# A change to a kernel

A Trainium2 kernel in raw Bass. Each change is traced through the code before it is run; then its result is given, and at the end why.

## The inputs

From the reference program:

~~~python
kernel_name = 'mk_flamingo_gated_d4_seqx_r8_5ed4c8'
~~~

The reference program's inputs, by name, type and shape:

~~~text
x: float32 [16, 128, 256]
ctx_2048: float32 [16, 128, 256]
g_xattn: float32 [4]
g_ffn: float32 [4]
L0_xattn_time_decay: float32 [256]
L0_xattn_time_first: float32 [256]
L0_ffn_input2: float32 [256, 256]
L0_ffn_scale: float32 []
L0_ffn_scale1: float32 []
L1_xattn_Wh: float32 [2, 128, 128]
L1_xattn_wg_w: float32 [256, 256]
L1_xattn_wo_w: float32 [256, 256]
L1_xattn_gn_gamma: float32 [256]
L1_xattn_gn_beta: float32 [256]
L1_ffn_gate_w: float32 [256, 32]
L1_ffn_wg: float32 [32, 256, 96]
L1_ffn_wu: float32 [32, 256, 96]
L1_ffn_wd: float32 [32, 96, 256]
L1_ffn_sg: float32 [256, 192]
L1_ffn_su: float32 [256, 192]
L1_ffn_sd: float32 [192, 256]
L2_ffn_gate_w: float32 [704, 256]
L2_ffn_up_w: float32 [704, 256]
L2_ffn_down_w: float32 [256, 704]
L2_ffn_gate_s: float32 [704]
L2_ffn_up_s: float32 [704]
L2_ffn_down_s: float32 [256]
L3_ffn_gate_w: float32 [1024, 256]
L3_ffn_gate_b: float32 [1024]
L3_ffn_val_w: float32 [1024, 256]
L3_ffn_val_b: float32 [1024]
L3_ffn_out_w: float32 [256, 1024]
L3_ffn_out_b: float32 [256]
~~~

## The kernel

This version passes the check below. Parts that the changes do not touch are left out, as marked.

~~~python
from contextlib import ExitStack
import concourse.bass as bass
from concourse import mybir
B, T, C = 16, 128, 256
P = 128
CH = C // P
GB = 4
NG = B // GB
W = GB * T
EPS = 1e-5
GN_EPS = 1e-3
F32 = mybir.dt.float32
# ... lines 13 to 19 left out
    def __init__(self, eng, sem, base=0, guard=None):
        self.eng, self.sem, self.base, self.guard, self.n = eng, sem, base, guard, 0
# ... lines 22 to 57 left out
    def sem(self, name):
        s = self.ctx.enter_context(self.nc.semaphore(f"{self.name}_{name}"))
        self.sems.append(s.num)
        return s
    def sb(self, name, shape, dt=F32):
        return self.ctx.enter_context(self.nc.sbuf_tensor(f"{self.name}_{name}", shape, dt))
# ... lines 64 to 67 left out
    def __init__(self, ph, stats, eps, scale=1.0):
        self.stats, self.eps, self.scale = stats, eps, scale
# ... lines 70 to 72 left out
        self.chain = ph.sem("norm_chain")
# ... lines 74 to 87 left out
        for _ in range(3):
# ... lines 89 to 101 left out
def load_phase(nc, ctx, a, g):
    ph = Phase(nc, ctx, "load")
    loaded = ph.sem("loaded")
# ... lines 105 to 124 left out
def wkv_phase(nc, ctx, a, g):
    ph = Phase(nc, ctx, "wkv")
# ... lines 127 to 137 left out
    sb = ph.sb("sb", [P, 2, CH, W])
    y = ph.sb("y", [P, 2, CH, W])
    psk = [ph.ps(f"k{i}", [P, CH, W]) for i in range(2)]
    psy = [ph.ps(f"y{i}", [P, GB, C]) for i in range(2)]
# ... lines 142 to 153 left out
    x_done = ph.sem("x_done")
    chain = ph.sem("chain")
# ... lines 156 to 249 left out
def fp8_phase(nc, ctx, a, g):
    ph = Phase(nc, ctx, "fp8")
# ... lines 252 to 255 left out
    scales = ph.sb("scales", [P, 2])
# ... lines 257 to 263 left out
    psy = [ph.ps(f"y{i}", [P, GB, C]) for i in range(2)]
    w_loaded = ph.sem("w_loaded")
    setup = ph.sem("setup")
    chain = ph.sem("chain")
# ... lines 268 to 272 left out
    x_done = ph.sem("x_done")
# ... lines 274 to 279 left out
    with nc.Block() as block:
# ... lines 281 to 285 left out
        def _(dve):
# ... lines 287 to 295 left out
            with dve.Fori(0, NG // 2) as j:
# ... lines 297 to 302 left out
                for k in range(2):
                    dve.wait_ge(y_ready, 2 * j + k + 1)
                    for i in range(GB):
# ... lines 306 to 308 left out
                        nc.vector.bn_stats(g.stats[:, b], g.x[:, b]).then_inc(x_done, 1)
            dve.wait_ge(x_done, B)
        @block.scalar
        def _(act):
            with act.Fori(0, NG // 2) as j:
                for k in range(2):
                    act.wait_ge(qt_made, 2 * j + k + 1)
                    nc.scalar.copy(qt[:, k], psq[k][:]).then_inc(qt_ready, 1)
# ... lines 317 to 334 left out
RH = 2
def retention_scores_phase(nc, ctx, a, g):
    ph = Phase(nc, ctx, "scores")
    norm = Norm(ph, g.stats, EPS)
    wh = ph.sb("wh", [P, RH, P])
# ... lines 340 to 343 left out
    xt = ph.sb("xt", [P, CH, W])
# ... lines 345 to 365 left out
    chain = ph.sem("chain")
    c_dram = a["ctx_t"].rearrange("h p (n w) -> n p h w", w=W)
    with nc.Block() as block:
        @block.sync
        def _(sp):
            sp.dma_start(wh[:], a["ret_wh"]).then_inc(w_loaded, 16)
# ... lines 372 to 398 left out
        def _(act):
            with act.Fori(0, NG) as n:
                act.wait_ge(xt_made, n + 1)
                nc.scalar.copy(xt[:], ps_a[:]).then_inc(xt_ready, 1)
                act.wait_ge(q_made, n + 1)
                nc.scalar.copy(qt[:], ps_b[:]).then_inc(q_ready, 1)
# ... lines 405 to 409 left out
        def _(pe):
            pe.wait_ge(w_loaded, 48)
            def group(j, k, first, last):
# ... lines 413 to 432 left out
                wide = ps_c[:].rearrange("p a b -> p (a b)")
# ... lines 434 to 445 left out
                wide = ps_b[:].rearrange("p a b -> p (a b)")
# ... lines 447 to 455 left out
def retention_out_phase(nc, ctx, a, g):
    ph = Phase(nc, ctx, "ret")
# ... lines 458 to 475 left out
    x_done = ph.sem("x_done")
    chain = ph.sem("chain")
# ... lines 478 to 480 left out
    with nc.Block() as block:
# ... lines 482 to 487 left out
        def _(act):
            with act.Fori(0, NG // 2) as j:
                for k in range(2):
                    act.wait_ge(o_made, 2 * j + k + 1)
                    dst = o[:, bass.ds((2 * j + k) * GB, GB)].rearrange("p b (h c) -> p h b c", h=RH)
                    nc.scalar.copy(dst, pso[k][:]).then_inc(o_ready, 1)
            with act.Fori(0, NG // 2) as j:
                for k in range(2):
                    act.wait_ge(yt_made, 2 * j + k + 1)
                    nc.scalar.copy(yt[:, k], pso[k][:].rearrange("p h b c -> p h (b c)")).then_inc(yt_ready, 1)
        @block.vector
        def _(dve):
# ... lines 500 to 506 left out
            with dve.Fori(0, NG // 2) as j:
                step = Steps(dve, chain, per * j)
                for k in range(2):
# ... lines 510 to 513 left out
                    step(nc.vector.tensor_tensor(yn[:, k], yn[:, k], over_batches(beta), ALU.add))
                    nc.vector.tensor_tensor(yn[:, k], yn[:, k], g.w[:, bass.ds(n * GB, GB)], ALU.mult).then_inc(
                        y_ready, 1)
                for k in range(2):
                    n = 2 * j + k
                    dve.wait_ge(z_ready, n + 1)
                    for i in range(GB):
                        b = n * GB + i
                        step(nc.vector.scalar_tensor_tensor(g.x[:, b], psz[k][:, i], g.gates[:, 1:2], g.x[:, b],
                                                            ALU.mult, ALU.add))
                        nc.vector.bn_stats(g.stats[:, b], g.x[:, b]).then_inc(x_done, 1)
            dve.wait_ge(x_done, B)
        @block.tensor
        def _(pe):
            for n in range(NG):
                if n >= 2:
                    pe.wait_ge(o_ready, n - 1)
                for h in range(RH):
                    ins = nc.tensor.matmul(pso[n % 2][:, h], g.at[:, h], g.v[:, n * GB:(n + 1) * GB, h * P:(h + 1) * P],
# ... lines 533 to 536 left out
            with pe.Fori(0, NG // 2) as j:
# ... lines 538 to 552 left out
def retention_phase(nc, ctx, a, g):
    ph = Phase(nc, ctx, "keep")
    g.v = ph.sb("v", [P, B, C])
    g.w = ph.sb("w", [P, B, C])
    g.at = ph.sb("at", [P, RH, T])
# ... lines 558 to 562 left out
NE, TOP, FE, FS = 32, 6, 96, 192
CR = 2 * (NE + 1)
PADS = 8
def split_norm(nc, ctx, a, g, name, router):
    ph = Phase(nc, ctx, name)
    norm = Norm(ph, g.stats, EPS)
    xn = ph.sb("xn", [P, 2, GB, C])
    xt = ph.sb("xt", [P, 2, CH, W])
    psx = [ph.ps(f"x{i}", [P, CH, W]) for i in range(2)]
# ... lines 572 to 574 left out
    high_ready = ph.sem("high_ready")
    low_ready = ph.sem("low_ready")
    if router:
# ... lines 578 to 584 left out
        parts = ph.sb("parts", [P, 2, GB, CR])
        psl = [ph.ps(f"l{i}", [P, GB, NE]) for i in range(2)]
        psc = [ph.ps(f"c{i}", [P, W]) for i in range(2)]
# ... lines 588 to 595 left out
        chain = ph.sem("chain")
        per = 2 * (GB + 3 + 1 + GB + 4 + 1)
    with nc.Block() as block:
# ... lines 599 to 603 left out
        def _(dve):
            norm.on_vector(nc, dve)
            if router:
# ... lines 607 to 610 left out
                nc.vector.memset(parts[:, :, :, CR - 1:CR], 0.0).then_inc(pads_ready, 1)
                dve.wait_ge(pads_ready, 4)
            with dve.Fori(0, NG // 2) as j:
# ... lines 614 to 617 left out
                if router:
                    step = Steps(dve, chain, per * j)
                    for k in range(2):
                        dve.wait_ge(scores_ready, 2 * j + k + 1)
                        for i in range(GB):
                            dve.sem_inc(passed, 1)
                            step(nc.vector.max(top[:, i], scores[:, k, i, 0:NE]))
                        step(nc.vector.tensor_reduce(total[:], top[:, :, 0:TOP], AX.X, ALU.add))
                        step(nc.vector.tensor_scalar(total[:], total[:], 1e-20, None, ALU.add))
                        step(nc.vector.reciprocal(total[:], total[:]))
                        step(nc.vector.tensor_copy(top[:, :, TOP:8], scores[:, k, :, NE:NE + 2]))
                        for i in range(GB):
                            dve.sem_inc(passed, 1)
# ... lines 631 to 634 left out
                        step(nc.vector.tensor_tensor(comb[:], comb[:], total[:].to_broadcast([P, GB, NE]), ALU.mult))
                        step(nc.vector.tensor_copy(comb_high[:], comb[:]))
                        step(nc.vector.tensor_copy(parts[:, k, :, 0:NE], comb_high[:]))
                        nc.vector.tensor_tensor(parts[:, k, :, NE + 1:2 * NE + 1], comb[:], comb_high[:],
                                                ALU.subtract).then_inc(parts_ready, 1)
        @block.scalar
        def _(act):
            with act.Fori(0, NG // 2) as j:
                for k in range(2):
                    n = 2 * j + k
                    act.wait_ge(xt_made, n + 1)
                    nc.scalar.copy(xt[:, k], psx[k][:]).then_inc(xt_ready, 1)
                    act.wait_ge(xt_ready, n + 1)
                    nc.scalar.copy(g.xh[:, :, bass.ds(n * W, W)], xt[:, k]).then_inc(high_ready, 1)
                if router:
# ... lines 650 to 653 left out
                    for k in range(2):
                        n = 2 * j + k
                        act.wait_ge(comb_made, n + 1)
                        nc.scalar.copy(g.cbt[:, bass.ds(n * W, W)], psc[k][0:CR, :]).then_inc(comb_ready, 1)
            act.wait_ge(high_ready, NG)
            if router:
                act.wait_ge(comb_ready, NG)
        @block.gpsimd
        def _(pool):
            with pool.Fori(0, NG // 2) as j:
                for k in range(2):
                    n = 2 * j + k
                    pool.wait_ge(high_ready, n + 1)
                    for h in range(CH):
                        nc.gpsimd.tensor_tensor(g.xl[:, h, bass.ds(n * W, W)], xt[:, k, h],
                                                g.xh[:, h, bass.ds(n * W, W)], ALU.subtract).then_inc(low_ready, 1)
            pool.wait_ge(low_ready, CH * NG)
        @block.tensor
        def _(pe):
            if router:
                pe.wait_ge(w_loaded, 16)
            with pe.Fori(0, NG // 2) as j:
                for k in range(2):
                    for i in range(GB):
                        pe.wait_ge(xn_ready, (2 * j + k) * GB + i + 1)
                        for h in range(CH):
                            ins = nc.tensor.transpose(psx[k][:, h, i * T:(i + 1) * T],
                                                      xn[:, k, i, h * P:(h + 1) * P], g.ident[:])
                    ins.then_inc(xt_made, 1)
                if router:
                    for k in range(2):
                        pe.wait_ge(xt_ready, 2 * j + k + 1)
                        for i in range(GB):
                            for h in range(CH):
                                ins = nc.tensor.matmul(psl[k][:, i], xt[:, k, h, i * T:(i + 1) * T], gate_w[:, h],
                                                       start=(h == 0), stop=(h == CH - 1))
                        ins.then_inc(logits_ready, 1)
                    for k in range(2):
                        pe.wait_ge(parts_ready, 2 * j + k + 1)
                        for i in range(GB):
                            ins = nc.tensor.transpose(psc[k][0:CR, i * T:(i + 1) * T], parts[:, k, i], g.ident[:])
# ... lines 695 to 718 stand in the diff
    hid_ready = ph.sem("hid_ready")
    hid_h_ready = ph.sem("hid_h_ready")
    hid_l_ready = ph.sem("hid_l_ready")
    down_done = ph.sem("down_done")
# ... lines 723 to 734 stand in the diff
        down = ph.sb("down", [P, C])
        scaled = ph.sb("scaled", [P, GB, C])
# ... lines 737 to 823 stand in the diff
                            u = starts[grp] + t
# ... lines 825 to 892 stand in the diff
    g.xl = ph.sb("xl", [P, CH, TOK], F32R)
    g.cbt = ph.sb("cbt", [CR, TOK], F32R)
    with ExitStack() as inner:
        split_norm(nc, inner, a, g, "router", True)
    with ExitStack() as inner:
        gated_ffn(nc, inner, a, g, "moe", [6, 6, 6, 4, 4], "moe_w", 5, combine="moe_sel")
def swiglu_phase(nc, ctx, a, g):
    ph = Phase(nc, ctx, "swi")
    g.xh = ph.sb("xh", [P, CH, TOK], F32R)
    g.xl = ph.sb("xl", [P, CH, TOK], F32R)
    with ExitStack() as inner:
        split_norm(nc, inner, a, g, "swi_norm", False)
    with ExitStack() as inner:
        gated_ffn(nc, inner, a, g, "ffn", [6], "swi_w", 6, scales=("swi_unit", "swi_down"))
HT = 8
BLK = 32
NBLK = P // BLK
NGRP = T // BLK
MAXROW = 3 * HT
SB = C // BLK
VC = (NBLK + 1) * 2 * HT
NS = 2 * NGRP
ON_VECTOR = (3, 7)
def channel_attention_phase(nc, ctx, a, g):
    ph = Phase(nc, ctx, "ca")
    norm = Norm(ph, g.stats, EPS)
    rstd_s = ph.sb("rstd_s", [P, B])
    sel_raw = ph.sb("sel_raw", [P, 2, NGRP, P])
    sel = ph.sb("sel", [P, 2, NGRP, P], F32R)
    spread = ph.sb("spread", [P, 2, C], F32R)
    pick = ph.sb("pick", [P, 2])
    kin = ph.sb("kin", [P, 2, NGRP, C])
    khi = ph.sb("khi", [P, NGRP, C], F32R)
    kst = ph.sb("kst", [P, 2, NGRP, C], F32R)
    kbd = [ph.sb(f"kbd{i}", [P, NGRP, NBLK, C], F32R) for i in range(2)]
    vin = ph.sb("vin", [P, 2, HT, SB * NGRP])
    vparts = ph.sb("vparts", [P, 2, 2, HT, SB * NGRP], F32R)
    vbd = [ph.sb(f"vbd{i}", [P, NBLK + 1, 2, HT, SB * NGRP], F32R) for i in range(2)]
# ... lines 931 to 942 left out
    at = ph.sb("at", [P, 2 * NGRP, NBLK, HT])
# ... lines 944 to 955 left out
    chain = ph.sem("chain")
# ... lines 957 to 970 left out
    high_ready = ph.sem("high_ready")
    low_ready = {True: ph.sem("low_by_vector"), False: ph.sem("low_by_pool")}
# ... lines 973 to 977 left out
    x_done = ph.sem("x_done")
# ... lines 979 to 982 left out
    def wait_low(eng, b, n):
        if n < 0:
            b, n = b - 1, n + NS
        if within(b):
            mine = n in ON_VECTOR
            same = [t for t in range(NS) if (t in ON_VECTOR) == mine]
            eng.wait_ge(low_ready[mine], len(same) * b + same.index(n) + 1)
    def take_low(eng, engine, b, n):
        mine = n in ON_VECTOR
        eng.wait_ge(high_ready, NS * b + n + 1)
        wait(eng, av_done, NS * b + n + 1 - BUFS)
        engine.tensor_tensor(prob_l[:, n % BUFS], prob[:, n % BUFS], prob_h[:, n % BUFS],
                             ALU.subtract).then_inc(low_ready[mine], 1)
    with nc.Block() as block:
        @block.sync
        def _(sp):
            sp.dma_start(sel_raw[:], a["ca_sel"]).then_inc(const_loaded, 16)
# ... lines 1000 to 1003 left out
            def body(b, k):
                other = (k + 1) % 2
                if within(b + 3):
                    wait(sp, kst_ready, b + 2)
                    sp.sem_inc(passed, 1)
                    wait(sp, vparts_ready, b + 2)
                    sp.sem_inc(passed, 1)
                    load(b + 3, other)
                def block_k(pair):
                    sp.wait_ge(kst_ready, b + 3)
                    sp.sem_inc(passed, 1)
                    wait(sp, s_made, NS * b + 4 * pair + 4)
                    sp.sem_inc(passed, 1)
                    for m in range(NBLK):
                        rows, grps = slice(BLK * m, BLK * (m + 1)), slice(2 * pair, 2 * pair + 2)
                        sp.dma_start(kbd[k][rows, grps, m].bitcast(F32), kst[rows, k, grps].bitcast(F32)).then_inc(kbd_ready[k][pair], 16)
                if within(b + 2):
                    block_k(0)
                if within(b + 1):
                    sp.wait_ge(vparts_ready, b + 2)
                    wait(sp, av_done, NS * (b - 1) + NS)
                    for m in range(NBLK):
                        rows = slice(BLK * m, BLK * (m + 1))
                        sp.dma_start(vbd[other][rows, m].bitcast(F32), vparts[rows, other].bitcast(F32)).then_inc(vbd_ready[other], 16)
                if within(b + 2):
                    block_k(1)
            body(-3, 1)
            sp.wait_ge(zeros_ready, 2 * (2 + NBLK))
            pipeline(sp, -2, B, B, 1, 3, body)
        @block.gpsimd
        def _(pool):
# ... lines 1035 to 1041 left out
            def body(b, k):
                for n in range(NS):
                    if within(b) and n not in ON_VECTOR:
                        take_low(pool, nc.gpsimd, b, n)
                    if n == 0 and within(b + 2):
                        pool.wait_ge(k_loaded[k], 16 * (b + 2 - k) + 32)
                        wait(pool, kst_ready, b + 2)
                        pool.sem_inc(passed, 1)
                        nc.gpsimd.tensor_scalar(khi[:], kin[:, k], pick[:, 1:2], 1.0, ALU.mult, ALU.mult).then_inc(
                            khi_ready, 1)
                    if n == 1 and within(b + 2):
                        if not isinstance(b, int) or b >= 0:
                            pool.wait_ge(vbd_ready[k], 32 * (b - k) + 64)
                        pool.sem_inc(passed, 1)
                        nc.gpsimd.tensor_scalar(vparts[:, k, 0], vin[:, k], 1.0, 0.0, ALU.mult, ALU.add).then_inc(
                            pool_chain, 1)
                        pool.wait_ge(pool_chain, b + 3)
                        nc.gpsimd.tensor_tensor(vparts[:, k, 1], vin[:, k], vparts[:, k, 0], ALU.subtract).then_inc(
                            vparts_ready, 1)
            pipeline(pool, -2, B, B, 1, 2, body)
        @block.vector
        def _(dve):
# ... lines 1064 to 1067 left out
            step(nc.vector.tensor_copy(sel[:], sel_raw[:]))
# ... lines 1069 to 1072 left out
            nc.vector.engine_nop().then_inc(const_ready, 1)
            def body(b, k):
                step = Steps(dve, chain, NDVE * (b + 2))
# ... lines 1076 to 1082 left out
                def add_max(batch, i, pair):
                    dve.wait_ge(rows_made, 2 * batch + pair + 1)
                    grps = slice(2 * pair, 2 * pair + 2)
                    nc.vector.tensor_tensor(qs_max[i][:, grps].rearrange("p g c -> p (g c)"), psq[:, pair],
                                            qs[i][:, grps].rearrange("p g c -> p (g c)"),
                                            ALU.add).then_inc(qm_ready, 1)
                def stack_k():
# ... lines 1090 to 1093 left out
                    nc.vector.scalar_tensor_tensor(kst[:, k], kin[:, k], pick[:, 0:1], khi[:], ALU.mult,
                                                   ALU.add).then_inc(kst_ready, 1)
                def make_q():
# ... lines 1097 to 1101 left out
                    nc.vector.tensor_tensor(ql[:], q[:], qh[:], ALU.subtract).then_inc(q_ready, 1)
# ... lines 1103 to 1111 left out
                def residual():
                    n = b - 2
                    dve.wait_ge(xt_made, b - 1)
                    nc.vector.scalar_tensor_tensor(g.x[:, n], psq[:, 1, 0:C], g.gates[:, 2:3], g.x[:, n], ALU.mult,
                                                   ALU.add).then_inc(x_done, 1)
# ... lines 1117 to 1137 left out
                if step.n < NDVE:
                    dve.sem_inc(chain, NDVE - step.n)
            pipeline(dve, -2, B + 1, B, 2, 2, body)
            dve.wait_ge(x_done, B)
            row_stats(nc, dve, g, stats_done)
        @block.scalar
        def _(act):
            def body(b, k):
                def evacuate(pair):
                    act.wait_ge(av_done, NS * (b - 1) + 4 * pair + 4)
                    if not isinstance(b, int) or b >= 2:
                        act.wait_ge(ot_made, b - 1)
                    nc.scalar.copy(osb[:, 2 * pair:2 * pair + 2], pso[0:VC, 2 * pair:2 * pair + 2]).then_inc(
                        o_ready, 1)
                for n in range(NS):
                    if within(b):
                        act.wait_ge(s_made, NS * b + n + 1)
                        wait_low(act, b, n - BUFS)
                        nc.scalar.activation(prob[:, n % BUFS], pss[:], ACT.Exp).then_inc(prob_ready, 1)
                    if n == 5 and within(b + 2):
                        act.wait_ge(qs_made, b + 3)
                        nc.scalar.copy(qs[k][:].rearrange("p g c -> p (g c)"),
                                       psq[:].rearrange("p a b -> p (a b)")).then_inc(qs_ready, 1)
                    if within(b):
                        act.wait_ge(prob_ready, NS * b + n + 1)
                        wait(act, av_done, NS * b + n + 1 - BUFS)
                        nc.scalar.copy(prob_h[:, n % BUFS], prob[:, n % BUFS]).then_inc(high_ready, 1)
                    if n in (0, 2) and within(b - 1):
                        evacuate(n // 2)
            pipeline(act, -2, B, B, 2, 2, body)
        @block.tensor
        def _(pe):
            pe.wait_ge(const_ready, 1)
            def body(b, k):
                other = (k + 1) % 2
                def stack_q():
                    pe.wait_ge(q_ready, b + 3)
                    wait(pe, qm_ready, 2 * (b + 1) + 1)
                    wait(pe, x_done, b - 1)
                    for grp in range(NGRP):
                        dst = psq[:, grp // 2, (grp % 2) * C:(grp % 2 + 1) * C]
# ... lines 1179 to 1181 left out
                def max_rows(batch, pair):
                    pe.wait_ge(max_done, NS * batch + 4 * pair + 4)
                    for grp in (2 * pair, 2 * pair + 1):
                        dst = psq[:, pair, (grp % 2) * C:(grp % 2 + 1) * C]
# ... lines 1186 to 1227 left out
                def transpose_sums():
# ... lines 1229 to 1231 left out
                    wait(pe, x_done, b - 1)
                    pe.sem_inc(passed, 1)
# ... lines 1234 to 1244 left out
                for n in range(NS):
# ... lines 1246 to 1251 left out
                    if n == 6 and within(b + 1):
                        if within(b + 2):
                            pe.wait_ge(qs_ready, b + 3)
                        wait(pe, x_done, b - 1)
# ... lines 1256 to 1271 left out
HH = P // HC
QH = HH // 2
NQ = HEADS // QH
def causal_attention_phase(nc, ctx, a, g):
    ph = Phase(nc, ctx, "causal")
# ... lines 1277 to 1320 left out
    x_done = ph.sem("x_done")
    chain = ph.sem("chain")
    NDVE = 2
    with nc.Block() as block:
        @block.sync
        def _(sp):
# ... lines 1327 to 1329 left out
            def body(b, k):
                wait(sp, kz_steps, HH * (b - 1))
                sp.sem_inc(passed, 1)
                wait(sp, vz_steps, CH * (b - 1))
                sp.sem_inc(passed, 1)
                sp.dma_start(kin[:, k], k_dram[b]).then_inc(kv_loaded[k], 16)
                sp.dma_start(vin[:, k], a["ctx"][b]).then_inc(kv_loaded[k], 16)
            pipeline(sp, 0, B - 1, B, 2, 0, body)
        @block.gpsimd
        def _(pool):
            pool.wait_ge(const_loaded, 32)
            pool.wait_ge(const_ready, 1)
            def body(b, k):
                other = (k + 1) % 2
                if within(b + 1):
                    wait(pool, av_done, NQ * b)
                    pool.sem_inc(passed, 1)
                    for h in range(CH):
                        cols = vz[other][:, h * HH:(h + 1) * HH].rearrange("p i c -> p (i c)")
                        diag = bass.AP(cols.tensor, cols.offset, [list(cols.ap[0]), [P + HC, HH], [1, HC]])
                        nc.gpsimd.tensor_scalar(
                            diag, vin[:, other, h * P:(h + 1) * P].rearrange("p (i c) -> p i c", c=HC), 1.0, 0.0,
                            ALU.mult, ALU.add).then_inc(vz_steps, 1)
                if within(b + 2):
                    pool.wait_ge(kv_loaded[k], 16 * (b + 2 - k) + 32)
                    wait(pool, s_made, CH * (b + 1))
                    pool.sem_inc(passed, 1)
                    for i in range(HH):
                        nc.gpsimd.tensor_scalar(kz[k][:, :, i], kin[:, k], hmask[:, i:i + 1], 1.0, ALU.mult,
                                                ALU.mult).then_inc(kz_steps, 1)
            pipeline(pool, -2, B, B, 1, 2, body)
        @block.vector
        def _(dve):
# ... lines 1363 to 1370 left out
            def body(b, k):
# ... lines 1372 to 1411 left out
        def _(act):
            def body(b, k):
                other = (k + 1) % 2
                def exponential(h):
                    n = CH * (b + 1) + h
                    act.wait_ge(s_ready, n + 1)
                    wait(act, pt_made, NQ * (b - 1) + 2 * h + 2)
                    wait(act, total_done, CH * (b - 1) + h + 1)
                    nc.scalar.activation(prob[other][:, h * HH:(h + 1) * HH], s[:, h], ACT.Exp).then_inc(prob_ready, 1)
                def transposed(u):
                    act.wait_ge(pt_made, NQ * b + u + 1)
                    wait(act, av_done, NQ * (b - 1) + u + 1)
                    nc.scalar.copy(pt[:, u * QH:(u + 1) * QH], psp[u % 2][:]).then_inc(pt_ready, 1)
                if within(b - 1):
                    act.wait_ge(av_done, NQ * b)
                    wait(act, xt_made, b - 1)
                    nc.scalar.copy(ot[:], pso[:]).then_inc(ot_ready, 1)
                for h in range(CH):
                    if within(b):
                        transposed(2 * h)
                        transposed(2 * h + 1)
                    if h == 1 and within(b + 2):
                        act.wait_ge(qt_made, b + 3)
                        nc.scalar.copy(qt[k][:], psq[:].rearrange("p (h t) -> p h t", t=T)).then_inc(qt_ready, 1)
                    if within(b + 1):
                        exponential(h)
            pipeline(act, -2, B, B, 2, 2, body)
        @block.tensor
        def _(pe):
            pe.wait_ge(const_ready, 1)
            def body(b, k):
                other = (k + 1) % 2
                def scores(h):
# ... lines 1445 to 1448 left out
                    for m in range(2):
                        dst = pss[h][:, 4 * m:4 * m + 4]
# ... lines 1451 to 1496 left out
HID = 4 * C
HB = HID // P
MAGIC_ROUND = 1.5 * 2.0 ** 23
def bit_phase(nc, ctx, a, g):
    ph = Phase(nc, ctx, "bit")
    norm = Norm(ph, g.stats, EPS)
    names = ("bit_gate_w", "bit_val_w", "bit_out_w")
    wide = CH * HID
# ... lines 1505 to 1521 left out
    hid = ph.sb("hid", [P, 2, HID])
# ... lines 1523 to 1538 left out
    chain = ph.sem("chain")
# ... lines 1540 to 1554 left out
    hid_ready = ph.sem("hid_ready")
    NDVE = 15
    with nc.Block() as block:
# ... lines 1558 to 1575 left out
        def _(dve):
# ... lines 1577 to 1592 left out
            def quantise(step, src, tmp, dst, n, k):
                m, inv, scale = (sx[:, k, 4 * n + i:4 * n + i + 1] for i in range(3))
# ... lines 1595 to 1600 left out
            def body(b, k):
# ... lines 1602 to 1628 left out
        def _(act):
            def body(b, k):
                other = (k + 1) % 2
                if within(b):
                    act.wait_ge(gv_made, b + 1)
                    act.wait_ge(sx_ready, b + 1)
                    wait(act, hid_ready, b - 1)
                    nc.scalar.activation(val[:, k], ps_v[:], ACT.Copy, scale=sx[:, k, 3:4]).then_inc(val_ready, 1)
                    act.wait_ge(pre_ready, b + 1)
                    nc.scalar.activation(act_g[:, k], pre[:, k], ACT.Silu).then_inc(silu_ready, 1)
                if within(b - 1):
                    act.wait_ge(ht_made, b)
                    wait(act, y_made, b - 2)
                    nc.scalar.copy(qht[:, other], ps_t[:]).then_inc(ht_ready, 1)
                if within(b + 2):
                    act.wait_ge(qt_made, b + 3)
                    wait(act, gv_made, b + 1)
                    nc.scalar.copy(qxt[:, k], ps_q[:]).then_inc(qt_ready, 1)
            pipeline(act, -2, B, B, 3, 2, body)
        @block.gpsimd
        def _(pool):
            pool.wait_ge(b_loaded, 48)
            def body(b, k):
                pool.wait_ge(val_ready, b + 1)
                nc.gpsimd.tensor_tensor(val[:, k], val[:, k], bias[1][:], ALU.add).then_inc(biased, 1)
                pool.wait_ge(silu_ready, b + 1)
                pool.wait_ge(biased, b + 1)
                wait(pool, h_ready, b - 1)
                nc.gpsimd.tensor_tensor(hid[:, k], act_g[:, k], val[:, k], ALU.mult).then_inc(hid_ready, 1)
            pipeline(pool, 0, B - 1, B, 2, 0, body)
        @block.tensor
        def _(pe):
# ... lines 1661 to 1667 left out
            def body(b, k):
                other = (k + 1) % 2
                if within(b + 1):
# ... lines 1671 to 1673 left out
                    for dst, w in ((ps_g, gate_w), (ps_v, val_w)):
                        for m in range(2):
                            cols = slice(m * HID // 2, (m + 1) * HID // 2)
# ... lines 1677 to 1701 left out
    ph = Phase(nc, ctx, "store")
# ... lines 1703 to 1721 left out
        g.gates = whole.sb("gates", [P, 8])
# ... lines 1723 to 1727 left out
def lay_out(x, ctx_2048, g_xattn, g_ffn, **w):
# ... lines 1729 to 1749 left out
    idx = np.arange(T)
# ... lines 1751 to 1755 left out
    def gated(gate, up, down, tiles):
        out = np.zeros((tiles, P, 3 * C), np.float32)
        for n, m in enumerate((gate, up)):
            wide = np.zeros((C, tiles * P), np.float32)
# ... lines 1760 to 1768 left out
    tiles = -(-units // P)
# ... lines 1770 to 1777 left out
    tiles = -(-inter // P)
    a["swi_w"] = gated(np.asarray(w["L2_ffn_gate_w"]).T, np.asarray(w["L2_ffn_up_w"]).T,
                       np.asarray(w["L2_ffn_down_w"]).T, tiles)
    unit = np.zeros((2, tiles * P), np.float32)
# ... lines 1782 to 1792 left out
    sel = np.zeros((P, 2, NGRP, NBLK, BLK // HT, HT), np.float32)
    for grp in range(NGRP):
# ... lines 1795 to 1799 left out
    part = np.arange(P) % BLK // HT
# ... lines 1801 to 1824 left out
~~~

## The check

Each version is built for the chip and then run in the instruction-level simulator with its race detector on. The run must end, and the outputs must be finite and agree with the reference within bounds. A version can fail by a data race, a semaphore race, a deadlock, NaN or inf, wrong values, a read of memory that it has not written, or a refusal by the build. The simulator fills memory that was never written with NaN and refuses most reads of bytes that still belong to an earlier tile.

## Change 1, to the kernel above

~~~diff
--- before.py
+++ after.py
@@ -695,24 +695,27 @@
                         ins.then_inc(comb_made, 1)
                 pe.wait_ge(low_ready, 2 * CH * j + 2 * CH)
 def gated_ffn(nc, ctx, a, g, name, groups, weights, gate, combine=None, scales=None):
+    assert all(n % 2 == 0 for n in groups) and sorted(groups, reverse=True) == list(groups)
     ph = Phase(nc, ctx, name)
     most = max(groups)
+    tiles = sum(groups)
     raw = ph.sb("raw", [P, most, 3 * C])
     high = [ph.sb(f"high{i}", [P, most, 3 * C], F32R) for i in range(min(2, len(groups)))]
     low = [ph.sb(f"low{i}", [P, most, 3 * C], F32R) for i in range(min(2, len(groups)))]
     silu = ph.sb("silu", [P, 2, W])
     prod = ph.sb("prod", [P, 2, W])
     hid = ph.sb("hid", [P, 2, W])
-    hid_h = ph.sb("hid_h", [P, 3, W], F32R)
-    hid_l = ph.sb("hid_l", [P, 3, W], F32R)
+    hid_h = ph.sb("hid_h", [P, 2, W], F32R)
+    hid_l = ph.sb("hid_l", [P, 2, W], F32R)
     psg = [ph.ps(f"g{i}", [P, W]) for i in range(2)]
     psu = [ph.ps(f"u{i}", [P, W]) for i in range(2)]
     psy = ph.ps("y", [P, GB * C])
+    tile_loaded = [ph.sem(f"tile_loaded{t}") for t in range(groups[0])]
     loaded = ph.sem("loaded")
     small_loaded = ph.sem("small_loaded")
+    small_ready = ph.sem("small_ready")
     high_ready = ph.sem("high_ready")
     low_ready = ph.sem("low_ready")
-    small_ready = ph.sem("small_ready")
     gu_made = ph.sem("gu_made")
     silu_ready = ph.sem("silu_ready")
     prod_ready = ph.sem("prod_ready")
@@ -723,12 +726,10 @@
     x_done = ph.sem("x_done")
     stats_done = ph.sem("stats_done")
     chain = ph.sem("chain")
-    tiles = sum(groups)
     if combine:
-        sel_raw = ph.sb("sel_raw", [CR, most * P])
+        sel_raw = ph.sb("sel_raw", [CR, tiles * P])
         sel = ph.sb("sel", [CR, tiles * P], F32R)
         psc = [ph.ps(f"c{i}", [P, W]) for i in range(2)]
-        sel_chain = ph.sem("sel_chain")
     if scales:
         unit = ph.sb("unit", [P, 2, tiles])
         down_in = ph.sb("down_in", [P, C])
@@ -737,87 +738,112 @@
     CHUNKS = TOK // W
     starts = [sum(groups[:i]) for i in range(len(groups))]
     counts = [CHUNKS * s for s in starts]
+    pieces = [0] + [groups[0] + (CHUNKS - 1) * sum(groups[1:i]) for i in range(1, len(groups))]
+    SMALLS = 2 if scales else 1
+    AHEAD = 2
+    def done(idx):
+        return AHEAD + idx + 1
     with nc.Block() as block:
         @block.sync
         def _(sp):
-            if scales:
-                sp.dma_start(unit[:], a[scales[0]]).then_inc(small_loaded, 16)
-                sp.dma_start(down_in[:], a[scales[1]]).then_inc(small_loaded, 16)
             for grp, n in enumerate(groups):
-                if combine:
-                    if grp:
-                        sp.wait_ge(small_ready, grp)
-                    sp.dma_start(sel_raw[:, 0:n * P], a[combine][:, starts[grp] * P:(starts[grp] + n) * P]).then_inc(
-                        small_loaded, 16)
                 if grp:
-                    sp.wait_ge(low_ready, grp)
-                sp.dma_start(raw[:, 0:n], a[weights][starts[grp]:starts[grp] + n].rearrange("n p w -> p n w")).then_inc(
-                    loaded, 16)
-        def split_high(act, grp):
-            n = groups[grp]
-            act.wait_ge(loaded, 16 * (grp + 1))
-            if grp >= 2:
-                act.wait_ge(down_done, 1 + counts[grp - 1])
-            nc.scalar.copy(high[grp % 2][:, 0:n], raw[:, 0:n]).then_inc(high_ready, 1)
-        def split_low(pool, grp):
-            n = groups[grp]
-            pool.wait_ge(high_ready, grp + 1)
-            if grp >= 2:
-                pool.wait_ge(down_done, 1 + counts[grp - 1])
-            nc.gpsimd.tensor_tensor(low[grp % 2][:, 0:n], raw[:, 0:n], high[grp % 2][:, 0:n], ALU.subtract).then_inc(
-                low_ready, 1)
+                    sp.wait_ge(low_ready, pieces[grp])
+                    src = a[weights][starts[grp]:starts[grp] + n].rearrange("n p w -> p n w")
+                    sp.dma_start(raw[:, 0:n], src).then_inc(loaded, 16)
+                else:
+                    for t in range(n):
+                        sp.dma_start(raw[:, t], a[weights][t]).then_inc(tile_loaded[t], 16)
+                if grp == 0 and combine:
+                    sp.dma_start(sel_raw[:], a[combine]).then_inc(small_loaded, 16)
+                if grp == 0 and scales:
+                    sp.dma_start(unit[:], a[scales[0]]).then_inc(small_loaded, 16)
+                    sp.dma_start(down_in[:], a[scales[1]]).then_inc(small_loaded, 16)
+        def piece(grp, c, t):
+            cols = bass.ds((c - 1) * C, C)
+            n = groups[grp + 1]
+            into = (grp + 1) % 2
+            return [x[:, t, cols] for x in (raw, high[into], low[into])], pieces[grp + 1] + (c - 1) * n + t
+        def over_chunks(eng, grp, body, peel):
+            if peel == 0:
+                body(0)
+            with eng.Fori(1 if peel == 0 else 0, CHUNKS if peel == 0 else CHUNKS - 1) as c:
+                body(c)
+            if peel:
+                body(CHUNKS - 1)
         @block.scalar
         def _(act):
-            split_high(act, 0)
+            for t in range(groups[0]):
+                act.wait_ge(tile_loaded[t], 16)
+                nc.scalar.copy(high[0][:, t], raw[:, t]).then_inc(high_ready, 1)
             for grp, n in enumerate(groups):
-                if grp + 1 < len(groups):
-                    split_high(act, grp + 1)
-                with act.Fori(0, CHUNKS) as c:
+                def body(c):
                     for t in range(n):
                         idx = counts[grp] + n * c + t
                         act.wait_ge(gu_made, idx + 1)
-                        act.wait_ge(prod_ready, 1 + idx - 1 if t >= 2 else 1 + counts[grp] + n * c)
-                        kw = {"scale": unit[:, 0, starts[grp] + t:starts[grp] + t + 1]} if scales else {}
+                        act.wait_ge(prod_ready, done(idx - 2))
+                        u = starts[grp] + t
+                        kw = {"scale": unit[:, 0, u:u + 1]} if scales else {}
                         nc.scalar.activation(silu[:, t % 2], psg[t % 2][:], ACT.Silu, **kw).then_inc(silu_ready, 1)
-                        act.wait_ge(hid_ready, idx + 1)
-                        act.wait_ge(down_done, 1 + idx - 2 if t >= 3 else 1 + counts[grp] + n * c)
-                        nc.scalar.copy(hid_h[:, t % 3], hid[:, t % 2]).then_inc(hid_h_ready, 1)
+                        if grp + 1 < len(groups) and not isinstance(c, int) and t < groups[grp + 1]:
+                            (src, dst, _), before = piece(grp, c, t)
+                            act.wait_ge(loaded, 16 * (grp + 1))
+                            act.wait_ge(down_done, done(counts[grp] - 1))
+                            nc.scalar.copy(dst, src).then_inc(high_ready, 1)
+                        act.wait_ge(hid_ready, done(idx))
+                        act.wait_ge(down_done, done(idx - 2))
+                        nc.scalar.copy(hid_h[:, t % 2], hid[:, t % 2]).then_inc(hid_h_ready, 1)
+                over_chunks(act, grp, body, 0)
         @block.gpsimd
         def _(pool):
-            split_low(pool, 0)
             for grp, n in enumerate(groups):
-                if grp + 1 < len(groups):
-                    split_low(pool, grp + 1)
-                with pool.Fori(0, CHUNKS) as c:
+                def body(c):
                     for t in range(n):
                         idx = counts[grp] + n * c + t
                         pool.wait_ge(hid_h_ready, idx + 1)
-                        nc.gpsimd.tensor_tensor(hid_l[:, t % 3], hid[:, t % 2], hid_h[:, t % 3],
+                        nc.gpsimd.tensor_tensor(hid_l[:, t % 2], hid[:, t % 2], hid_h[:, t % 2],
                                                 ALU.subtract).then_inc(hid_l_ready, 1)
+                        if grp + 1 < len(groups) and not isinstance(c, int) and t < groups[grp + 1]:
+                            (src, part, dst), before = piece(grp, c, t)
+                            pool.wait_ge(high_ready, before + 1)
+                            nc.gpsimd.tensor_tensor(dst, src, part, ALU.subtract).then_inc(low_ready, 1)
+                over_chunks(pool, grp, body, 0)
         @block.vector
         def _(dve):
-            nc.vector.engine_nop().then_inc(prod_ready, 1)
-            nc.vector.engine_nop().then_inc(x_done, 1)
-            nc.vector.engine_nop().then_inc(hid_l_ready, 1)
+            for sem in (prod_ready, hid_ready, hid_l_ready, x_done):
+                dve.sem_inc(sem, AHEAD)
+            dve.wait_ge(small_loaded, 16 * SMALLS)
             if scales:
-                dve.wait_ge(small_loaded, 32)
                 nc.vector.tensor_scalar(down[:], down_in[:], g.gates[:, gate:gate + 1], None, ALU.mult).then_inc(
                     small_ready, 1)
                 dve.wait_ge(small_ready, 1)
+            for t in range(groups[0]):
+                dve.wait_ge(high_ready, t + 1)
+                nc.vector.tensor_tensor(low[0][:, t], raw[:, t], high[0][:, t], ALU.subtract).then_inc(low_ready, 1)
+                if combine and t == 0:
+                    nc.vector.tensor_copy(sel[:], sel_raw[:]).then_inc(small_ready, 1)
+            def residual(grp, c):
+                dve.wait_ge(down_done, done(counts[grp] + groups[grp] * (c + 1) - 1))
+                xs = g.x[:, bass.ds(c * GB, GB)]
+                ys = psy[:].rearrange("p (b c) -> p b c", c=C)
+                if scales:
+                    wide = down[:].rearrange("p (o c) -> p o c", o=1).to_broadcast([P, GB, C])
+                    nc.vector.tensor_tensor(scaled[:], ys, wide, ALU.mult).then_inc(chain, 1)
+                    dve.wait_ge(chain, CHUNKS * grp + c + 1)
+                    nc.vector.tensor_tensor(xs, scaled[:], xs, ALU.add).then_inc(x_done, 1)
+                else:
+                    nc.vector.scalar_tensor_tensor(xs, ys, g.gates[:, gate:gate + 1], xs, ALU.mult,
+                                                   ALU.add).then_inc(x_done, 1)
             for grp, n in enumerate(groups):
-                if combine:
-                    dve.wait_ge(small_loaded, 16 * (grp + 1))
-                    nc.vector.tensor_copy(sel[:, starts[grp] * P:(starts[grp] + n) * P], sel_raw[:, 0:n * P]).then_inc(
-                        small_ready, 1)
-                with dve.Fori(0, CHUNKS) as c:
+                def body(c):
                     for t in range(n):
                         idx = counts[grp] + n * c + t
                         dve.wait_ge(silu_ready, idx + 1)
-                        dve.wait_ge(hid_l_ready, 1 + idx - 1 if t >= 2 else 1 + counts[grp] + n * c)
+                        dve.wait_ge(hid_l_ready, done(idx - 2))
                         if combine:
                             nc.vector.tensor_tensor(prod[:, t % 2], silu[:, t % 2], psu[t % 2][:], ALU.mult).then_inc(
                                 prod_ready, 1)
-                            dve.wait_ge(prod_ready, 1 + idx + 1)
+                            dve.wait_ge(prod_ready, done(idx))
                             nc.vector.tensor_tensor(hid[:, t % 2], prod[:, t % 2], psc[t % 2][:], ALU.mult).then_inc(
                                 hid_ready, 1)
                         else:
@@ -825,68 +851,67 @@
                             nc.vector.scalar_tensor_tensor(hid[:, t % 2], psu[t % 2][:], unit[:, 1, u:u + 1],
                                                            silu[:, t % 2], ALU.mult, ALU.mult).then_inc(hid_ready, 1)
                             nc.vector.engine_nop().then_inc(prod_ready, 1)
-                    dve.wait_ge(down_done, 1 + counts[grp] + n * c + n)
-                    xs = g.x[:, bass.ds(c * GB, GB)]
-                    ys = psy[:].rearrange("p (b c) -> p b c", c=C)
-                    if scales:
-                        wide = down[:].rearrange("p (o c) -> p o c", o=1).to_broadcast([P, GB, C])
-                        nc.vector.tensor_tensor(scaled[:], ys, wide, ALU.mult).then_inc(chain, 1)
-                        dve.wait_ge(chain, CHUNKS * grp + c + 1)
-                        nc.vector.tensor_tensor(xs, scaled[:], xs, ALU.add).then_inc(x_done, 1)
-                    else:
-                        nc.vector.scalar_tensor_tensor(xs, ys, g.gates[:, gate:gate + 1], xs, ALU.mult,
-                                                       ALU.add).then_inc(x_done, 1)
-            dve.wait_ge(x_done, 1 + CHUNKS * len(groups))
+                        if t == 0:
+                            if not isinstance(c, int):
+                                residual(grp, c - 1)
+                            elif grp:
+                                residual(grp - 1, CHUNKS - 1)
+                over_chunks(dve, grp, body, 0)
+            residual(len(groups) - 1, CHUNKS - 1)
+            dve.wait_ge(x_done, AHEAD + CHUNKS * len(groups))
             row_stats(nc, dve, g, stats_done)
         @block.tensor
         def _(pe):
-            pe.sem_inc(down_done, 1)
+            pe.sem_inc(down_done, AHEAD)
+            pe.wait_ge(small_ready, 1)
+            def up(grp, c, t):
+                n, wh, wl = groups[grp], high[grp % 2], low[grp % 2]
+                idx = counts[grp] + n * c + t
+                pe.wait_ge(hid_ready, done(idx - 2))
+                if grp == 0:
+                    pe.wait_ge(low_ready, t + 1)
+                else:
+                    pe.wait_ge(low_ready, pieces[grp] + (CHUNKS - 2) * n + t + 1)
+                cols = bass.ds(c * W, W)
+                for dst, off in ((psg[t % 2], 0), (psu[t % 2], C)):
+                    m = 0
+                    for h in range(CH):
+                        at = slice(off + h * P, off + (h + 1) * P)
+                        for wt, xt in ((wh, g.xh), (wl, g.xh), (wh, g.xl)):
+                            ins = nc.tensor.matmul(dst[:], wt[:, t, at], xt[:, h, cols], start=(m == 0),
+                                                   stop=(m == 3 * CH - 1))
+                            m += 1
+                if combine:
+                    u = starts[grp] + t
+                    ins = nc.tensor.matmul(psc[t % 2][:], sel[:, u * P:(u + 1) * P], g.cbt[:, cols], start=True,
+                                           stop=True)
+                ins.then_inc(gu_made, 1)
+            def down_product(grp, c, t):
+                n, wh, wl = groups[grp], high[grp % 2], low[grp % 2]
+                idx = counts[grp] + n * c + t
+                pe.wait_ge(hid_l_ready, done(idx))
+                if t == 0:
+                    pe.wait_ge(x_done, AHEAD + CHUNKS * grp + c)
+                for i in range(GB):
+                    at = slice(i * T, (i + 1) * T)
+                    for m, (ht, wt) in enumerate(((hid_h, wh), (hid_h, wl), (hid_l, wh))):
+                        ins = nc.tensor.matmul(psy[:, i * C:(i + 1) * C], ht[:, t % 2, at], wt[:, t, 2 * C:3 * C],
+                                               start=(t == 0 and m == 0 and i % 2 == 0),
+                                               stop=(t == n - 1 and m == 2), skip_group_check=True)
+                ins.then_inc(down_done, 1)
+            for t in range(2):
+                up(0, 0, t)
             for grp, n in enumerate(groups):
-                wh, wl = high[grp % 2], low[grp % 2]
-                pe.wait_ge(low_ready, grp + 1)
-                if combine:
-                    pe.wait_ge(small_ready, grp + 1)
-                def up(c, t):
-                    idx = counts[grp] + n * c + t
-                    if t >= 2:
-                        pe.wait_ge(hid_ready, idx - 1)
-                    elif not (grp == 0):
-                        pe.wait_ge(hid_ready, counts[grp] + n * c)
-                    else:
-                        pe.wait_ge(prod_ready, 1 + counts[grp] + n * c)
-                        pe.wait_ge(down_done, 1 + counts[grp] + n * c)
-                    cols = bass.ds(c * W, W)
-                    for dst, off in ((psg[t % 2], 0), (psu[t % 2], C)):
-                        m = 0
-                        for h in range(CH):
-                            at = slice(off + h * P, off + (h + 1) * P)
-                            for wt, xt in ((wh, g.xh), (wl, g.xh), (wh, g.xl)):
-                                ins = nc.tensor.matmul(dst[:], wt[:, t, at], xt[:, h, cols], start=(m == 0),
-                                                       stop=(m == 3 * CH - 1))
-                                m += 1
-                    if combine:
-                        u = starts[grp] + t
-                        ins = nc.tensor.matmul(psc[t % 2][:], sel[:, u * P:(u + 1) * P], g.cbt[:, cols], start=True,
-                                               stop=True)
-                    ins.then_inc(gu_made, 1)
-                def down_product(c, t):
-                    idx = counts[grp] + n * c + t
-                    pe.wait_ge(hid_l_ready, 1 + idx + 1)
-                    if t == 0:
-                        pe.wait_ge(x_done, 1 + CHUNKS * grp + c)
-                    for i in range(GB):
-                        at = slice(i * T, (i + 1) * T)
-                        for m, (ht, wt) in enumerate(((hid_h, wh), (hid_h, wl), (hid_l, wh))):
-                            ins = nc.tensor.matmul(psy[:, i * C:(i + 1) * C], ht[:, t % 3, at], wt[:, t, 2 * C:3 * C],
-                                                   start=(t == 0 and m == 0 and i % 2 == 0),
-                                                   stop=(t == n - 1 and m == 2), skip_group_check=True)
-                    ins.then_inc(down_done, 1)
-                with pe.Fori(0, CHUNKS) as c:
-                    for t in range(n + 2):
-                        if t < n:
-                            up(c, t)
-                        if t >= 2:
-                            down_product(c, t - 2)
+                def body(c):
+                    for t in range(n):
+                        if t + 2 < n:
+                            up(grp, c, t + 2)
+                        elif not isinstance(c, int):
+                            up(grp, c + 1, t + 2 - n)
+                        elif grp + 1 < len(groups):
+                            up(grp + 1, 0, t + 2 - n)
+                        down_product(grp, c, t)
+                over_chunks(pe, grp, body, CHUNKS - 1)
 def experts_phase(nc, ctx, a, g):
     ph = Phase(nc, ctx, "exp")
     g.xh = ph.sb("xh", [P, CH, TOK], F32R)
~~~

### Trace

1. Hunks in order.
- Header: an assert on `groups`, with `tiles` moved up.
- `hid_h` and `hid_l` go from three slots to two.
- New `tile_loaded{t}` semaphores; `small_ready` moves and `sel_chain` goes.
- `sel_raw` grows to `tiles * P` columns.
- New `pieces`, `SMALLS`, `AHEAD = 2` and `done`.
- sync: group 0 of `raw` loads per tile, later groups load whole on `loaded`, and the constants load once.
- scalar: group 0 is split per tile; later groups are split in column thirds inside the tile loop.
- gpsimd: the same thirds for `low`.
- vector: `sem_inc` seeds, group 0's `low`, one `sel` copy, and the residual delayed past the next chunk's first tile.
- tensor: `up` runs two tiles ahead across chunks and groups.

2. Constants. NG=4 and W=512. `g.cbt` takes NG*W columns, so TOK=2048 and CHUNKS=4.
- For moe, groups are [6,6,6,4,4], starts 0,6,12,18,22, counts 0,24,48,72,88, tiles 26.
- `pieces` is [0, 6, 24, 42, 54].
- For ffn, groups are [6].
- The assert holds for both. Every n is even, so `t % 2` equals idx parity across chunks and groups.

3. Space for moe, per partition.
- `raw` is 6*768*4 = 18432, and with two `high` and two `low` that makes 92160.
- `silu`, `prod` and `hid` take 12288; `hid_h` and `hid_l` take 8192.
- `sel_raw` and `sel` take 13312 each, 26624 together. The phase sums to 139264.
- `g.xh`, `g.xl` and `g.cbt` add 16384+16384+8192 = 40960.
- `g.x` adds 16384, while ident, gates and stats stay below 2 KiB.
- That is about 198000 against roughly 212992 usable (the Trainium skill's SBUF page gives about 208 KiB). The growth is 6144 bytes. The full list of whole-kernel buffers is left out, but the margin is about 14 KiB.
- PSUM: `psg` 2, `psu` 2, `psy` 2, `psc` 2, which is eight banks as before.

4. Do the loads reach their readers?
- Scalar waits `tile_loaded[t]` at 16, one DMA each.
- `loaded` no longer counts group 0. For grp=0 the wait is 16*(0+1)=16, met by group 1's DMA; for grp=3 it is 64, met by group 4's. The constant matches.
- `small_loaded` sees one DMA for moe (16) or two for ffn (32), and vector waits for the full total.
- Scalar reads `unit` with no wait of its own. `gu_made` comes from tensor, which waited `small_ready` 1, which vector incremented after `small_loaded` 32, so the read is ordered.
- `sel` is copied whole before `small_ready` rises, so every later `u` slice is written.

5. Is `raw` overwritten too early?
- Group 1's DMA waits `low_ready` 6. Vector's six subtractions each follow `high_ready` t+1, so both readers are finished.
- Group 2's DMA waits 24. Group 1's thirds carry numbers 6+(c-1)*6+t+1 for c=1..3, ending at 24. Group 3's waits 42 and group 4's waits 54 (42+12), which agree.

6. `low_ready` has two incrementers, vector and gpsimd. Could a wait be met by the wrong one? Gpsimd's first piece needs `high_ready` 7, which needs `loaded` 16, which needs sync's `low_ready` 6. All vector increments therefore precede gpsimd's. `hid_l_ready` is similar: vector's seed precedes the `hid` that gpsimd's first increment depends on.

7. Does the split overwrite weights in use?
- At grp=1, c=1, pieces for group 2 go to buffer 0, last used by group 0. Scalar waits `down_done` done(23)=26, the seed 2 plus 24 products; tensor finishes in order, so the `up` reads are over too.
- Gpsimd's write follows the matching `high_ready`, so it inherits this.
- For grp=0, done(-1)=2 is met by the seed and buffer 1 is fresh.
- grp=2 to 3: `t < 4` inside n=6, all four tiles covered, columns (c-1)*256 with c=1..3 covering 768.

8. Does tensor read split weights only when complete?
- `up(1,0,0)` waits 6+2*6+0+1 = 19, the third-2 piece of tile 0. Thirds 0 and 1 had lower numbers from the same in-order chain of waits.
- `up(3,0,0)` waits 42+8+1 = 51, again its third 2.
- Group 0 waits t+1, vector's tile t. `down_product` uses the same tile after its `up`.

9. Two-slot buffers, at idx i.
- `psg`, `psu` and `psc`: `up` waits `hid_ready` i+1, meaning hid(i-2) is complete. That follows silu(i-2), and prod(i-2) through `prod_ready` done(i-2).
- `silu`: scalar waits `prod_ready` done(i-2). In ffn the trailing `engine_nop` may not be proof of completion, but `gu_made` i+1 already implies hid(i-2).
- `prod` and `hid`: `hid_l_ready` done(i-2) implies both readers of hid(i-2) finished.
- `hid_h`: `down_done` done(i-2) covers tensor, and gpsimd transitively. `hid_l`: gpsimd waits `hid_h_ready` i+1, which scalar gave after that same `down_done`. Two slots suffice.
- First trip, i=0: all the `done(i-2)` waits are for 1 against seeds of 2. At i=1 they are for 2, still met.

10. Deadlock at a chunk turn, moe c=0 to 1.
- Tensor issues up(1,0), down(0,4), up(1,1), down(0,5), up(1,2), down(1,0).
- up(1,1) needs hid(0,5), whose `hid_l_ready` condition concerns tile 3. down(0,5) needs hid_l(0,5), whose `hid_h` needs down(0,3).
- Vector does tile (1,0), then waits `down_done` done(5)=8, which down(0,5) gives. up(1,2) needs hid(1,0), issued before the residual.
- down(1,0) waits `x_done` 2+1=3, given by that residual. No cycle appears.

11. Deadlock at a group turn.
- `up(1,0,0)` in tensor's body(3), t=4, precedes down(0,3,4). It needs the `low` piece at (0,3,0), which gpsimd issues after hid_l(0,3,0) and so after scalar's hid_h(0,3,0); that waits for no product later than down(0,2,4), which tensor issued before this `up`.
- up(1,0,1) needs (0,3,1), which likewise waits only for products that tensor issued earlier. No piece waits on a later product: scalar's wait at (1,1,0) is for down 23, already passed by its own earlier waits.
- In the last group's body(3), t=4 and 5 of ffn (2 and 3 of moe's last) issue no `up`.

12. Trip ranges. For scalar, gpsimd and vector, body(0) then `Fori(1, 4)`; for tensor, `Fori(0, 3)` then body(3). Tensor's c+1 reaches 3, column offset 1536, within 2048. `(c - 1) * C` reaches 512, ending at 768.

13. Residual and `psy`.
- Residual (0,3) is run at grp=1, c=0, waiting done(23)=26. down(1,0,0) waits `x_done` 2+4=6, four residuals plus seed.
- Final wait is 2+20=22 for moe, 6 for ffn.
- `scaled` is rewritten only after `x_done`, tensor and `down_done`, so add and next multiply are ordered. `chain` waits are 1..4.
- In `psy` each bank holds two 256-column groups; the even one starts, the odd finds cleared bits, as the PSUM page's disjoint-column idiom allows. The interleaved `up` writes hit other banks.

14. Operand legality. Gpsimd touches only SBUF. Vector's group-0 subtraction and `sel` copy are SBUF, and each residual takes one PSUM tensor. Scalar's copies cover 256 SBUF columns.

15. Weighing. The riskiest new access is the in-loop write of `high[into]` during the previous group; `act.wait_ge(down_done, done(counts[grp] - 1))` closes it. No fault remains in the printed lines. What is left is risk in unseen whole-kernel space and builder handling of the new loop bounds, so the forecast is a pass.

Verdict before the run: it passes the check (chance of passing: 86 in 100).

### Result

The version passed the check.

## Why change 1 passed

A near version failed with a semaphore race:

~~~text
SemaphoreRace: Activation (I-2552) waits for semaphore $173 moe_loaded >= 16, which can be met by SP (I-2534) (incremented it to 16) and also by SP (I-2539) (incremented it to 96): on hardware the wait may pass after either.
~~~

From that version to this one:

~~~diff
--- before.py
+++ after.py
@@ -711,4 +711,5 @@
     psu = [ph.ps(f"u{i}", [P, W]) for i in range(2)]
     psy = ph.ps("y", [P, GB * C])
+    tile_loaded = [ph.sem(f"tile_loaded{t}") for t in range(groups[0])]
     loaded = ph.sem("loaded")
     small_loaded = ph.sem("small_loaded")
@@ -749,8 +750,9 @@
                 if grp:
                     sp.wait_ge(low_ready, pieces[grp])
-                for t in range(n) if grp == 0 else [None]:
-                    part = slice(0, n) if t is None else slice(t, t + 1)
-                    src = a[weights][starts[grp] + part.start:starts[grp] + part.stop]
-                    sp.dma_start(raw[:, part], src.rearrange("n p w -> p n w")).then_inc(loaded, 16)
+                    src = a[weights][starts[grp]:starts[grp] + n].rearrange("n p w -> p n w")
+                    sp.dma_start(raw[:, 0:n], src).then_inc(loaded, 16)
+                else:
+                    for t in range(n):
+                        sp.dma_start(raw[:, t], a[weights][t]).then_inc(tile_loaded[t], 16)
                 if grp == 0 and combine:
                     sp.dma_start(sel_raw[:], a[combine]).then_inc(small_loaded, 16)
@@ -773,5 +775,5 @@
         def _(act):
             for t in range(groups[0]):
-                act.wait_ge(loaded, 16 * (t + 1))
+                act.wait_ge(tile_loaded[t], 16)
                 nc.scalar.copy(high[0][:, t], raw[:, t]).then_inc(high_ready, 1)
             for grp, n in enumerate(groups):
@@ -786,5 +788,5 @@
                         if grp + 1 < len(groups) and not isinstance(c, int) and t < groups[grp + 1]:
                             (src, dst, _), before = piece(grp, c, t)
-                            act.wait_ge(loaded, 16 * (groups[0] + grp + 1))
+                            act.wait_ge(loaded, 16 * (grp + 1))
                             act.wait_ge(down_done, done(counts[grp] - 1))
                             nc.scalar.copy(dst, src).then_inc(high_ready, 1)
~~~

The easiest break was the opening split. Scalar copies each `raw[:, t]` as soon as its own load lands, while six tile loads are in flight. The change gives each load its own counter: `sp.dma_start(raw[:, t], a[weights][t]).then_inc(tile_loaded[t], 16)`, met by `act.wait_ge(tile_loaded[t], 16)`. One DMA raises each counter, so 16 means that tile.

The near version put all six on `loaded` and waited `16 * (t + 1)`. Its message reports the first such wait: `moe_loaded >= 16` can be met by SP (I-2534), which raised it to 16, or by SP (I-2539), which raised it to 96 = 6 × 16. These are likely the first and sixth tile loads.

The rule is in the message and in the Trainium skill's page on DMA: loads are not completed in issue order, and two in flight on one semaphore can fill each other's count. On a chip that wait could pass with tile 0 partly stale (not run).

`loaded` now counts only the later groups. Each of those DMAs sits behind `sp.wait_ge(low_ready, pieces[grp])`: 6, 24, 42, 54 for moe. Each value needs the previous load to be landed and split, so one is in flight at a time and `16 * (grp + 1)` has one meaning.

The trace in hindsight. The forecast was right. Step 4 decided it: "one DMA each" for `tile_loaded[t]`, and "`loaded` no longer counts group 0". Step 5 supplies the gates at 6, 24, 42 and 54 that keep one later load in flight. Step 4 never states the rule about shared counters, and step 15 ranks the in-loop write of `high[into]` as riskier than the start-up loads.

The last sentence of step 14 is too narrow: 256 columns holds for the in-loop thirds, while scalar's group-0 copies cover 768 columns and its copies into `hid_h` cover 512, all of them in SBUF. Recounted and agreeing: the 139264 bytes, the 6144 growth, the waits 19 and 51, done(23) = 26, and the final waits 22 and 6.

Step 3 rested on left-out whole-kernel buffers, and step 15 kept the builder's handling of the loop bounds open; the pass settles both for this build.

To carry over. When one load is cut into several DMAs in flight together and each piece is consumed early, check that every partial wait counts a semaphore raised by that piece alone, or that a wait keeps the next DMA from being issued until the earlier one has landed.
